# A change to a kernel

A Trainium2 kernel in raw Bass. Each change is traced through the code before it is run; then its result is given, and at the end why.

## The inputs

From the reference program:

~~~python
kernel_name = 'mk_gnn_resnorm_d1_gnn_r8_658456'
_drawn_inputs = setup_inputs
def setup_inputs(seed: int=0):
    np.random.seed(seed)
    _w = jnp.asarray
    def _rec_inputs():
        import jax
        import jax.numpy as jnp
        _gk = jax.random.key(seed)
        x = -0.0005121 + 1.001 * jax.random.normal(jax.random.fold_in(_gk, 1), (12500, 64), jnp.float32)
        src = jax.random.randint(jax.random.fold_in(_gk, 2), (400000,), 0, 12500, jnp.int32)
        dst = jnp.minimum((12500 * jax.random.uniform(jax.random.fold_in(_gk, 3), (400000,)) ** 2.0).astype(jnp.int32), 99999)
        _o = jnp.argsort(dst, stable=True)
        src = src[_o]
        dst = dst[_o]
        edge_attr_64 = -9.77346e-05 + 0.999888 * jax.random.normal(jax.random.fold_in(_gk, 12), (400000, 64), jnp.float32)
        return (x, src, dst, edge_attr_64)
    x, src, dst, edge_attr_64 = _rec_inputs()
    def _L0_gnn_setup():
        import jax, jax.numpy as jnp
        import numpy as np
        N_NODES = 6250
        N_EDGES = 100000
        NDIM_IN = 64
        EDIM = 64
        NDIM_OUT = 64
        key = jax.random.key(seed)
        ks = jax.random.split(key, 8)
        def xav(k, shape):
            fan_in, fan_out = (shape[0], shape[-1])
            std = np.sqrt(2.0) * np.sqrt(2.0 / (fan_in + fan_out))
            return jax.random.normal(k, shape, dtype=jnp.float32) * std
        return {'nfeats': jax.random.normal(ks[0], (N_NODES, NDIM_IN), dtype=jnp.float32), 'efeats': jax.random.normal(ks[1], (N_EDGES, EDIM), dtype=jnp.float32), 'W_ne': xav(ks[2], (NDIM_IN + EDIM, NDIM_OUT)), 'W_attn': xav(ks[3], (2 * NDIM_IN + EDIM, 1)), 'b_attn': jnp.zeros((1,), dtype=jnp.float32), 'W_out': xav(ks[4], (NDIM_IN + NDIM_OUT, NDIM_OUT)), 'src': jax.random.randint(ks[5], (N_EDGES,), 0, N_NODES, dtype=jnp.int64 if jax.config.jax_enable_x64 else jnp.int32), 'dst': jax.random.randint(ks[6], (N_EDGES,), 0, N_NODES, dtype=jnp.int64 if jax.config.jax_enable_x64 else jnp.int32)}
    _L0_gnn_all = _L0_gnn_setup()
    _L0_gnn_in = {k: v for k, v in _L0_gnn_all.items() if k in ('W_ne', 'W_attn', 'b_attn', 'W_out')}
    del _L0_gnn_all
    return {'x': x, 'src': src, 'dst': dst, 'edge_attr_64': edge_attr_64, 'L0_gnn_W_ne': _L0_gnn_in['W_ne'], 'L0_gnn_W_attn': _L0_gnn_in['W_attn'], 'L0_gnn_b_attn': _L0_gnn_in['b_attn'], 'L0_gnn_W_out': _L0_gnn_in['W_out']}
def setup_inputs(seed=0):
    import zlib
    import numpy as np
    out = dict(_drawn_inputs(seed))
    spreads = {}
    factors = {}
    for name, (base, spread) in spreads.items():
        noise = np.random.default_rng([zlib.crc32(name.encode()), seed]).standard_normal(out[name].shape)
        drawn = base * np.exp(spread * noise) if base else spread * noise
        out[name] = jnp.asarray(drawn.astype(out[name].dtype))
    for name, factor in factors.items():
        out[name] = (out[name] * factor).astype(out[name].dtype)
    return out
~~~

## The kernel

This version passes the check below. Parts that the changes do not touch are left out, as marked.

~~~python
from contextlib import ExitStack
import concourse.bass as bass
from concourse import mybir
F32 = mybir.dt.float32
I32 = mybir.dt.int32
U32 = mybir.dt.uint32
ALU = mybir.AluOpType
ACT = mybir.ActivationFunctionType
AX = mybir.AxisListType.X
AXY = mybir.AxisListType.XY
P = 128
J = 8
ST = P * J
RING = 10
LAG = 2
LEAD = 3
AHEAD = 3
F = 64
XW = F + 1
LEADIN = 15
EF_AT = 529
ONE_PAST = EF_AT + 8 * F
SLOT = 1056
AW = 2 * XW
SLOPE = 0.01
EPS = 1e-5
FAR = 2.0 ** 48
UNSEEN = 1e24
KEEP = 1e30
TINY = 1e-30
CB = 14
BACK = 6
WIDE = 28
def graph_attention(nc, x, src, dst, ef, w_ne, w_att, b_att, w_out, out):
    N, E = x.shape[0], src.shape[0]
    NB = -(-N // P)
    NL = N - (NB - 1) * P
    NT = -(-E // ST)
    JL = (E - (NT - 1) * ST) // P
    TURNS = (NT - 1) // RING
    PAIRS = NB // 2
    YT = YS = 7
    TC = -(-NT // P)
    EVENTS = (TURNS - YT) * RING // 2
    LAST = NB - BACK
    GROUP = RING // 2
    assert NT + 3 * EVENTS + GROUP + 1 <= J * 2 * F and 2 * RING + GROUP + 2 < WIDE
    assert TURNS * RING == NT - 1 and JL * P + (NT - 1) * ST == E and 4 < JL < J
    assert E >= ST and 4 < BACK <= 8 and 0 < LAST and TURNS > YT + 2
    assert YT * YS == PAIRS and 2 * PAIRS == NB and YS <= RING and YT < TURNS - 1
    chunks = [(b, min(CB, NB - b)) for b in range(0, NB, CB)]
    ctx = ExitStack()
    with ctx:
        def sb(name, shape, dt=F32):
            return ctx.enter_context(nc.sbuf_tensor(name, shape, dt))
        def ps(name, shape, dt=F32):
            return ctx.enter_context(nc.psum_tensor(name, shape, dt))
        def sem(name):
            return ctx.enter_context(nc.semaphore(name))
        bounds_i = nc.dram_tensor("bounds_i", (TC * P, 2), I32, kind="Internal").ap()
        bounds_f = nc.dram_tensor("bounds_f", (TC * P, 2), F32, kind="Internal").ap()
        scores = nc.dram_tensor("scores", (2, ST), F32, kind="Internal").ap()
# ... lines 63 to 80 left out
        accv = acc[:, :].rearrange("p (b f) -> p b f", f=AW)
        node = sb("node", [P, NB + 1, 3])
        V = sb("V", [P, LEADIN + RING * SLOT + (J - 1) * XW + 2 * (EF_AT - J + 1) - SLOT])
# ... lines 84 to 91 left out
        turns = trip[:, :].rearrange("a (k w) -> a k w", w=WIDE)
        lowf = sb("lowf", [P, NT, 2])
        nidbias = sb("nidbias", [P, NT])
        half = sb("half", [P, NT, 2])
# ... lines 96 to 128 left out
        firsts = prod[0:1, 0:NT]
        ones = prod[0:1, NT:NT + EVENTS]
        reach = prod[0:1, NT + EVENTS:NT + 2 * EVENTS]
        order = prod[0:1, NT + 2 * EVENTS:NT + 3 * EVENTS + GROUP + 1]
# ... lines 133 to 140 left out
        psS = ps("psS", [P, ST])
        psT = ps("psT", [P, 2, 512])
        psG = ps("psG", [P, 512])
# ... lines 144 to 185 left out
        merged = sem("merged")
# ... lines 187 to 194 left out
        added = sem("added")
        rescaled = sem("rescaled")
# ... lines 197 to 199 left out
        table = sem("table")
        zs_ready = sem("zs_ready")
        z_turned = sem("z_turned")
        z_copied = sem("z_copied")
# ... lines 204 to 211 left out
        fin_q = sem("fin_q")
        std_ready = sem("std_ready")
        rs_ready = sem("rs_ready")
        scaled = sem("scaled")
        rows_out = [sem(f"rows_out{q}") for q in range(GROUP)]
# ... lines 217 to 223 left out
        def freed(s, k):
            return k + (1 if s == RING - 1 else 0)
        block = ctx.enter_context(nc.Block())
        def edge_rows(dram, t):
            return dram[bass.ds(t * ST, ST)] if not isinstance(t, int) else dram[t * ST:(t + 1) * ST]
        @block.sync
        def _(sp):
            full = NT - 1
            def load_src(t, s):
                sp.dma_start(srcs[:, s, :], edge_rows(src, t).rearrange("(p j) -> p j", j=J).bitcast(U32)).then_inc(idx_in[s], 16)
            def load_ef(t, s):
                sp.dma_start(Ve[:, s, :, :], (ef[bass.ds(t * ST, ST), :]).rearrange("(p j) f -> p j f", j=J)).then_inc(ef_in[s], 16)
            def load_dst(t, r):
                sp.dma_start(dbc[:, r, :], edge_rows(dst, t).rearrange("(a e) -> a e", a=1).broadcast_to((P, ST))).then_inc(d_in[r], 16)
            def store_scores(n, r):
                sp.wait_ge(u_done, n + 1)
                sp.dma_start(scores[r, :].rearrange("(p j) -> p j", j=J), u[:, r, :]).then_inc(u_out, 16)
            def spread_scores(n, r):
                sp.wait_ge(u_out, 16 * n + 16)
                sp.dma_start(ubc[:, r, :], scores[r:r + 1, :].broadcast_to((P, ST))).then_inc(u_in[r], 16)
# ... lines 244 to 265 left out
            sp.dma_start(turns[:, TURNS, 0:2], bounds_i[NT - 1:NT, :]).then_inc(trip_in, 16)
            sp.dma_start(lowf[:, :, :], bounds_f[0:NT, :].rearrange("t k -> (t k)").rearrange("(a b) -> a b", a=1).broadcast_to((P, NT * 2)).rearrange("p (t k) -> p t k", k=2)).then_inc(lowf_in, 16)
            for n in range(2):
                store_scores(n, n)
# ... lines 270 to 276 left out
            def step(k, s):
                t, n, r = RING * k + s, RING * k + (s - RING + LEAD), (s + LEAD) % 2
                store_scores(n, r)
                load_dst(n, r)
                spread_scores(n, r)
                if not isinstance(k, int) or s + AHEAD < RING:
                    ahead = (s + AHEAD) % RING
                    sp.wait_ge(h_in[ahead], 16 * J * (k + (1 if s + AHEAD >= RING else 0)))
                    load_src(t + AHEAD, ahead)
                sp.wait_ge(v_free[s], freed(s, k))
                load_ef(t, s)
            for s in range(AHEAD):
                sp.wait_ge(h_in[s], 16 * J)
                load_src(RING + s, s)
            blocks = [sp.alloc_register(f"block_sp{q}") for q in range(GROUP)]
            def finished(k):
                at = WIDE * (k - 2) + 2 * RING
                sp.load(blocks, trip[0:1, bass.ds(at, GROUP)] if not isinstance(k, int) else trip[0:1, at:at + GROUP])
            def store_rows(k, q):
                m = k - YT - 2
                at = sp.snap(blocks[q], min_val=0, max_val=NB - 3)
                sp.wait_ge(rows_out[q - 1], 16 * (m + 3) if q else 16 * (m + 2))
                sp.wait_ge(scaled, m + 2)
                sp.dma_start(out[bass.ds(at * P, P), :], ro[:, q, :]).then_inc(rows_out[q], 16)
            with sp.Fori(1, YT + 2) as k:
                for s in range(RING):
                    step(k, s)
            sp.wait_ge(table, 1)
            with sp.Fori(YT + 2, TURNS - 1) as k:
                finished(k)
                for s in range(RING):
                    step(k, s)
                    if 3 <= s < 3 + GROUP:
                        store_rows(k, s - 3)
            finished(TURNS - 1)
            for s in range(RING):
                if s == RING - AHEAD:
                    sp.wait_ge(h_in[0], 16 * J * TURNS)
                    sp.dma_start(srcs[:, 0, 0:JL], src[full * ST:E].rearrange("(p j) -> p j", j=JL).bitcast(U32)).then_inc(idx_in[0], 16)
                step(TURNS - 1, s)
                if 3 <= s < 3 + GROUP:
                    store_rows(TURNS - 1, s - 3)
            finished(TURNS)
            for s in range(RING - LEAD):
# ... lines 321 to 326 left out
                if s == 0:
                    sp.wait_ge(v_free[0], TURNS)
                    sp.dma_start(Ve[:, 0, 0:JL, :], ef[full * ST:E, :].rearrange("(p j) f -> p j f", j=JL)).then_inc(ef_in[0], 16)
            sp.wait_ge(u_done, full + 1)
            sp.dma_start(scores[full % 2, 0:JL * P].rearrange("(p j) -> p j", j=JL), u[:, full % 2, 0:JL]).then_inc(u_out, 16)
            sp.wait_ge(dnone_set, 1)
            sp.dma_start(dbc[:, full % 2, 0:JL * P], dst[full * ST:E].rearrange("(a e) -> a e", a=1).broadcast_to((P, JL * P))).then_inc(d_in[full % 2], 16)
            sp.dma_start(dbc[:, full % 2, JL * P:ST], dnone[:, :]).then_inc(d_in[full % 2], 16)
            spread_scores(full, full % 2)
            finished(TURNS + 1)
            for q in range(GROUP - 1):
                store_rows(TURNS + 1, q)
            for q in range(GROUP):
                sp.wait_ge(rows_out[q], 16 * (TURNS - YT) + (32 if q < GROUP - 1 else 16))
            sp.wait_ge(back_rows, 1)
            sp.dma_start(out[LAST * P:(NB - 1) * P, :].rearrange("(b p) f -> p b f", p=P), y0[:, LAST:NB - 1, :]).then_inc(out_done, 16)
            sp.dma_start(out[(NB - 1) * P:N, :], y0[0:NL, NB - 1, :]).then_inc(out_done, 16)
            sp.wait_ge(out_done, 32)
        @block.gpsimd
        def _(pool):
# ... lines 347 to 355 left out
            def gather(s, n):
                for j in range(n):
                    nc.gpsimd.indirect_dma_start(Vx[:, s, j, 1:XW], None, x[:, :],
                                                 bass.IndirectOffsetOnAxis(ap=srcs[:, s, j:j + 1], axis=0)).then_inc(h_in[s], 16)
            for s in range(RING):
                pool.wait_ge(idx_in[s], 16)
# ... lines 362 to 379 left out
        def _(act):
# ... lines 381 to 406 left out
            def y_pair(n):
                act.wait_ge(y_ready, n + 2)
                nc.scalar.copy(xsT[:, :], xT_y)
                nc.scalar.copy(y1[:, bass.ds(2 * n, 2), :].rearrange("p b f -> p (b f)"), y_out).then_inc(y_copied, 1)
            def x_pair(n):
                nc.scalar.copy(xs[:, :], xt[:, bass.ds(2 * n, 2), :].rearrange("p b f -> p (b f)")).then_inc(xs_ready, 1)
# ... lines 413 to 416 left out
            def weights_out(i):
                act.wait_ge(turned, g)
                nc.scalar.copy(pT[:, i, :], psT[:, i, :]).then_inc(pt[i], 1)
            def supertile(k, s, ahead):
                t = RING * k + s
                windows = act.snap(coming[s], min_val=1, max_val=NB)
                if ahead:
                    act.wait_ge(d_in[s % 2], 16 * (RING // 2 * k + s // 2) + 16)
                else:
                    act.wait_ge(d_in[s % 2], 16 * (t // 2) + 32)
                with act.Fori(0, windows) as w:
                    act.wait_ge(lowf_in, 16)
                    if ahead:
                        nc.scalar.activation(nbias[:, :], nidbias[:, bass.ds(t, 1)], ACT.Identity, bias=wshift[:, bass.ds(w, 1)]).then_inc(nbias_done, 1)
                    else:
                        here = act.snap(at_block, min_val=0, max_val=NB - 1)
                        nc.scalar.activation(nbias[:, :], nidlast[:, :], ACT.Identity, bias=wshift[:, bass.ds(here, 1)]).then_inc(nbias_done, 1)
                    act.wait_ge(nbias_done, g)
                    nc.scalar.activation(psS[:, :], dbc[:, s % 2, :], ACT.Square, bias=nbias[:, 0:1], scale=FAR).then_inc(sq_done, 1)
                    weights_out(0)
                    weights_out(1)
                    if not ahead:
                        act.wait_ge(z_turned, late)
                        nc.scalar.copy(zTs[:, :], zT_ps).then_inc(z_copied, 1)
                        for q in range(GROUP - 1):
                            act.wait_ge(rows_out[q], 16 * (TURNS - YT) + 32)
                        act.wait_ge(scaled, late_rows)
                        rows = act.snap(of_block, min_val=0, max_val=NB - 3)
                        act.dma_start(out[bass.ds(rows * P, P), :], ro[:, GROUP - 1, :]).then_inc(late_out, 16)
                        act.reg_add(late_rows, late_rows, 1)
                        act.reg_add(sent, sent, 16)
                    act.wait_ge(nn_done, g)
                    nc.scalar.activation(ebias[:, :], wnode[:, :], ACT.Identity, bias=nn[:, 0:1], scale=-1.0).then_inc(ebias_done, 1)
                    act.wait_ge(ebias_done, g)
                    nc.scalar.activation(psE[:, :], um[:, :], ACT.Exp, bias=ebias[:, 1:2], scale=SLOPE)
                    nc.scalar.activation(zb[:, :], um[:, :], ACT.Exp, bias=ebias[:, 0:1]).then_inc(e_done, 1)
                    act.wait_ge(rescaled, g)
                    nc.scalar.activation(alpha[:, :], half[:, bass.ds(t, 1), :].rearrange("p a k -> p (a k)"), ACT.Exp, scale=ebias[:, 2:3]).then_inc(alpha_done, 1)
                    if not ahead:
                        act.reg_add(of_block, at_block, -BACK)
                        act.reg_alu(of_block, of_block, 0, ALU.max)
                        act.reg_add(at_block, at_block, 1)
                        act.wait_ge(fin_q, late_var)
                        nc.scalar.activation(fs[:, GROUP - 1:GROUP], fv[:, GROUP - 1:GROUP], ACT.Sqrt, bias=epsv[:, 0:1], scale=1.0 / F).then_inc(std_ready, 1)
                        act.reg_add(late_var, late_var, 1)
                        act.reg_add(late, late, 1)
                    act.reg_add(g, g, 1)
            def counts(k):
                act.load(coming, trip[0:1, bass.ds(WIDE * k, 2 * RING)].rearrange("a (t k) -> a t k", k=2)[:, :, 1])
            act.wait_ge(trip_in, 32)
            act.wait_ge(node_set, 1)
            with act.Fori(0, YT) as k:
                counts(k)
                for s in range(RING):
# ... lines 471 to 473 left out
                    if s < YS:
                        y_pair(YS * k + s)
            def deviations(n, q, m):
                act.wait_ge(fin_q, n)
                nc.scalar.activation(fs[:, q:q + m], fv[:, q:q + m], ACT.Sqrt, bias=epsv[:, 0:1], scale=1.0 / F).then_inc(std_ready, 1)
                nc.scalar.activation(junk[:, :], epsv[:, :], ACT.Exp)
            act.wait_ge(table, 1)
            with act.Fori(YT, TURNS) as k:
                counts(k)
                for s in range(RING):
                    supertile(k, s, True)
                    if s % 2:
                        act.wait_ge(z_turned, GROUP * (k - YT) + s // 2 + 2)
                        nc.scalar.copy(zTs[:, :], zT_ps).then_inc(z_copied, 1)
                    if s == 1:
                        deviations(k - YT + 1, 0, GROUP)
            act.wait_ge(z_done, EVENTS + 1)
            act.wait_ge(y_ready, PAIRS + 2)
            nc.scalar.copy(y1[:, NB:NB + 2, :].rearrange("p b f -> p (b f)"), y_out).then_inc(y_copied, 1)
            deviations(TURNS - YT + 1, 0, GROUP)
            at_block, late, late_rows, late_var, of_block, sent = (act.alloc_register(n) for n in ("at_block", "late_act", "late_rows", "late_var", "of_block_act", "sent"))
            act.reg_mov(sent, 16)
            act.wait_ge(table, 1)
            act.load([at_block, coming[0]], ends[0:1, 0:2])
            act.load([of_block], trip[0:1, WIDE * (TURNS - 1) + 2 * RING + GROUP - 1:WIDE * (TURNS - 1) + 2 * RING + GROUP])
            act.reg_mov(late, EVENTS + 2)
            act.reg_mov(late_rows, TURNS - YT + 2)
            act.reg_mov(late_var, TURNS - YT + 2)
            act.wait_ge(rows_out[GROUP - 1], 16 * (TURNS - YT) + 16)
            supertile(TURNS, 0, False)
            weights_out(0)
            weights_out(1)
            act.wait_ge(scaled, late_rows)
            rows = act.snap(of_block, min_val=0, max_val=NB - 3)
            act.dma_start(out[bass.ds(rows * P, P), :], ro[:, GROUP - 1, :]).then_inc(late_out, 16)
            act.reg_add(sent, sent, 16)
            act.wait_ge(back_turned, 1)
            nc.scalar.copy(pT[:, 0, :], psT[:, 0, :])
            nc.scalar.copy(pT[:, 1, 0:(BACK - 4) * P], psT[:, 1, 0:(BACK - 4) * P]).then_inc(back_copied, 1)
            act.wait_ge(late_out, sent)
            act.wait_ge(back_var, 1)
            nc.scalar.activation(fs[:, :], fv[:, :], ACT.Sqrt, bias=epsv[:, 0:1], scale=1.0 / F).then_inc(back_std, 1)
        @block.vector
        def _(dve):
            steps = [0]
            def step(ins):
                steps[0] += 1
                ins.then_inc(dve_step, 1)
                dve.wait_ge(dve_step, steps[0])
# ... lines 523 to 541 left out
            def dot(b, n, w, dest):
                step(nc.vector.tensor_tensor(prod[:, 0:n * F].rearrange("p (b f) -> p b f", f=F), xt[:, b:b + n, 0:F],
                                             wa[:, w * F:(w + 1) * F].unsqueeze(1).broadcast_to((P, n, F)), ALU.mult))
                return nc.vector.tensor_reduce(dest, prod[:, 0:n * F].rearrange("p (b f) -> p b f", f=F), AX, ALU.add)
# ... lines 546 to 570 left out
            def edge_product(s):
                for k, rows in enumerate((Vx[:, s, :, 1:XW], Ve[:, s, :, :])):
                    last = nc.vector.tensor_tensor(prod[:, k * J * F:(k + 1) * J * F].rearrange("p (j f) -> p j f", f=F), rows,
                                                   wa_v[:, k:k + 1, :].broadcast_to((P, J, F)), ALU.mult)
                return last
            def edge_score(i):
                return nc.vector.tensor_reduce(u[:, i, :], prod[:, :].rearrange("p (k j f) -> p j k f", k=2, f=F), AXY, ALU.add)
# ... lines 578 to 620 left out
            coming_block = [dve.alloc_register(f"coming_block{i}") for i in range(RING)]
            coming_count = [dve.alloc_register(f"coming_count{i}") for i in range(RING)]
            dve.reg_mov(g, 1)
            for i in range(LAG + 1):
                dve.reg_mov(tile_of[i], 0)
                dve.reg_mov(block_of[i], 0)
            shares = psS[:, 0:2 * AW].rearrange("p (k w) -> p k w", k=2)
            def offsets():
                return (dve.snap(block_of[0], min_val=0, max_val=NB - 1), dve.snap(tile_of[2], min_val=0, max_val=NT - 1),
                        dve.snap(block_of[2], min_val=0, max_val=NB - 1), dve.snap(block_of[1], min_val=0, max_val=NB - 1))
            def weigh():
                dve.wait_ge(e_done, g)
                nc.vector.tensor_tensor(e1[:, :], zb[:, :], psE[:, :], ALU.max).then_inc(mx_done, 1)
            def share_out(tb):
                dve.wait_ge(turned, g)
                nc.vector.tensor_tensor(shares, psG[:, 0:AW].unsqueeze(1).broadcast_to((P, 2, AW)),
                                        half[:, bass.ds(tb, 1), :].rearrange("p a k -> p (a k)").unsqueeze(2).broadcast_to((P, 2, AW)), ALU.mult).then_inc(merged, 1)
            def merge(bb):
                dve.wait_ge(merged, g)
                nc.vector.tensor_tensor(accv[:, bass.ds(bb, 2), :], accv[:, bass.ds(bb, 2), :], shares, ALU.add).then_inc(added, 1)
            def rescale(bb):
                dve.wait_ge(added, g)
                nc.vector.tensor_tensor(accv[:, bass.ds(bb, 2), :], accv[:, bass.ds(bb, 2), :], alpha[:, :].unsqueeze(2).broadcast_to((P, 2, AW)), ALU.mult).then_inc(rescaled, 1)
            def pass_on():
                for i in range(LAG, 0, -1):
                    dve.reg_mov(tile_of[i], tile_of[i - 1])
                    dve.reg_mov(block_of[i], block_of[i - 1])
                dve.reg_add(block_of[0], block_of[0], 1)
                dve.reg_add(g, g, 1)
# ... lines 650 to 659 left out
            def prepare(f):
                b = bass.ds(f, 1)
                dve.wait_ge(z_turned, fp)
                dve.wait_ge(fin_r, fe)
                dve.wait_ge(rescaled, settled)
                nc.vector.tensor_scalar(fl[:, 0:1], accv[:, b, 0], TINY, None, ALU.max).then_inc(fin_l, 1)
                dve.wait_ge(fin_l, fp)
                nc.vector.reciprocal(fl[:, 0:1], fl[:, 0:1]).then_inc(fin_rl, 1)
                dve.wait_ge(fin_rl, fp)
                nc.vector.tensor_scalar(zs[:, :], accv[:, b, 1:1 + 2 * F].rearrange("p b f -> p (b f)"), fl[:, 0:1], None, ALU.mult).then_inc(zs_ready, 1)
                dve.reg_add(fp, fp, 1)
            def finish_block(f, q, product):
                b = bass.ds(f, 1)
                dve.wait_ge(z_done, product)
                nc.vector.tensor_tensor(zs[:, 0:F], z_out, y0[:, b, :].rearrange("p b f -> p (b f)"), ALU.add).then_inc(fin_y, 1)
                dve.wait_ge(fin_y, fe)
                nc.vector.scalar_tensor_tensor(fout[:, q, :], zs[:, 0:F], 0.0, xt[:, b, :].rearrange("p b f -> p (b f)"), ALU.max, ALU.add).then_inc(fin_r, 1)
                dve.reg_add(fe, fe, 1)
            def fold(q, n):
                squares = prod[:, 0:n * F].rearrange("p (b f) -> p b f", f=F)
                dve.wait_ge(fin_r, fe)
                nc.vector.tensor_reduce(fm[:, q:q + n], fout[:, q:q + n, :], AX, ALU.add).then_inc(fin_m, 1)
                dve.wait_ge(fin_m, ff)
                nc.vector.scalar_tensor_tensor(ro[:, q:q + n, :], fm[:, q:q + n].unsqueeze(2).broadcast_to((P, n, F)), -1.0 / F, fout[:, q:q + n, :], ALU.mult, ALU.add).then_inc(fin_c, 1)
                dve.wait_ge(fin_c, ff)
                nc.vector.tensor_tensor(squares, ro[:, q:q + n, :], ro[:, q:q + n, :], ALU.mult).then_inc(fin_s, 1)
                dve.wait_ge(fin_s, ff)
                nc.vector.tensor_reduce(fv[:, q:q + n], squares, AX, ALU.add).then_inc(fin_q, 1)
                dve.reg_add(ff, ff, 1)
            def finish_one(k, q):
                dve.wait_ge(y_ready, PAIRS + 2)
                dve.wait_ge(y_copied, PAIRS + 1)
                dve.wait_ge(z_turned, fp)
                finish_block(dve.snap(finish[q], min_val=0, max_val=NB - 3), q, fe)
            def scale(q, n):
                nc.vector.reciprocal(rs[:, q:q + n], fs[:, q:q + n]).then_inc(rs_ready, 1)
                dve.wait_ge(rs_ready, fd)
                nc.vector.tensor_tensor(ro[:, q:q + n, :], ro[:, q:q + n, :], rs[:, q:q + n].unsqueeze(2).broadcast_to((P, n, F)), ALU.mult).then_inc(scaled, 1)
                dve.reg_add(fd, fd, 1)
            def fold_group(k):
                for q in range(GROUP):
                    dve.wait_ge(rows_out[q], 16 * (k - YT + 1))
                fold(0, GROUP)
            def scale_late():
                dve.wait_ge(std_ready, late_std)
                scale(GROUP - 1, 1)
                dve.reg_add(late_std, late_std, 1)
            def tabulate():
                step(nc.vector.tensor_copy(firsts[:, 0:NT - 1].rearrange("a (k t) -> a k t", t=RING), turns[:, 0:TURNS, 0:2 * RING:2]))
                step(nc.vector.tensor_copy(firsts[:, NT - 1:NT], turns[:, TURNS, 0:1]))
                d = 1
                while d < NT:
                    step(nc.vector.tensor_tensor(firsts[:, 0:NT - d], firsts[:, 0:NT - d], firsts[:, d:NT], ALU.min))
                    d *= 2
                step(nc.vector.memset(ones[:, :], 1.0))
                step(nc.vector.memset(order[:, :], 0.0))
                step(nc.vector.tensor_scalar(reach[:, :], firsts[:, RING * YT:RING * YT + 2 * EVENTS:2], float(NB - 3), None, ALU.min))
                step(nc.vector.tensor_tensor_scan(final[:, :], ones[:, :], reach[:, :], 0.0, ALU.add, ALU.min))
                for j in range(GROUP + 2):
                    step(nc.vector.tensor_copy(turns[:, YT:TURNS, 2 * RING + j], order[:, j:j + EVENTS:GROUP]))
                step(nc.vector.tensor_copy(ends_f[:, 1:2], turns[:, TURNS, 0:1]))
                step(nc.vector.tensor_scalar(ends_f[:, 0:1], final[:, EVENTS - 3:EVENTS - 2], float(BACK - 2), ends_f[:, 1:2], ALU.add, ALU.min))
                step(nc.vector.tensor_scalar(ends_f[:, 1:2], ends_f[:, 0:1], -1.0, float(NB), ALU.mult, ALU.add))
                step(nc.vector.tensor_copy(ends[:, :], ends_f[:, :]))
                dve.sem_inc(table, 1)
            def supertile(k, s, left, y_steps=None, finishing=False):
# ... lines 726 to 731 left out
                with dve.Fori(0, coming_count[s]):
# ... lines 733 to 739 left out
                    nc.vector.tensor_tensor(picked[:, :, :], node[:, bass.ds(b, 2), :],
                                            half[:, ts, :].rearrange("p a k -> p (a k)").unsqueeze(2).broadcast_to((P, 2, 3)), ALU.mult).then_inc(wn0, 1)
                    dve.wait_ge(wn0, g)
                    nc.vector.tensor_tensor(wnode[:, :], picked[:, 0, :], picked[:, 1, :], ALU.add)
# ... lines 744 to 748 left out
                    dve.wait_ge(cmax_done, g)
                    nc.vector.scalar_tensor_tensor(bounds[:, :], slopes[:, :], cmax[:, 0:1], wnode[:, :], ALU.mult, ALU.add).then_inc(bounds_done, 1)
                    dve.wait_ge(bounds_done, g)
                    nc.vector.tensor_reduce(nn[:, :], bounds[:, :], AX, ALU.min).then_inc(nn_done, 1)
                    dve.wait_ge(nn_done, g)
                    nc.vector.scalar_tensor_tensor(node[:, bass.ds(b, 2), 2], keep[:, ts, :].rearrange("p a k -> p (a k)"), nn[:, 0:1], node[:, bass.ds(b, 2), 2],
                                                   ALU.add, ALU.min).then_inc(node_set, 1)
                    share_out(tb)
                    merge(bb)
                    rescale(bb1)
                    if left == 0 or finishing and s % 2 == 1:
                        dve.reg_mov(settled, g)
                    pass_on()
                    if left == 0:
                        finish_block(dve.snap(of_block, min_val=0, max_val=LAST - 1), GROUP - 1, product)
# ... lines 764 to 767 left out
                        dve.reg_add(at_block, at_block, 1)
                        dve.reg_add(of_block, at_block, -BACK)
                        dve.reg_alu(of_block, of_block, 0, ALU.max)
                if finishing and s == 0:
                    fold_group(k)
                if finishing and s == 3:
                    dve.wait_ge(std_ready, k - YT + 1)
                    scale(0, GROUP)
                if finishing and s % 2 == 0:
                    finish_one(k, s // 2)
                if finishing and s == 0:
                    dve.wait_ge(fin_q, k - YT + 1)
                if finishing and s % 2 == 1:
                    prepare(dve.snap(finish[s // 2 + 2], min_val=0, max_val=NB - 3))
                if left >= 2:
                    done = t + 3 if isinstance(t, int) else produced
                    dve.wait_ge(ef_in[s2], 16 * k2 + 16)
                    if not isinstance(t, int):
                        dve.reg_mov(produced, t + 3)
                    dve.wait_ge(h_in[s2], 16 * J * k2 + 16 * (J if left != 2 else JL))
                    if y_steps is not None:
                        dve.wait_ge(y_ready, y_steps + 1)
# ... lines 790 to 792 left out
                    dve.wait_ge(u_done, done)
            def counts(k, more=()):
                n = 2 * RING + len(more)
                dve.load([r for pair in zip(coming_block, coming_count) for r in pair] + list(more),
                         trip[0:1, bass.ds(WIDE * k, n)] if not isinstance(k, int) else trip[0:1, WIDE * k:WIDE * k + n])
            with dve.Fori(0, YT) as k:
                counts(k)
                for s in range(RING):
                    supertile(k, s, RING, YS * k + min(s, YS))
            tabulate()
            with dve.Fori(YT, TURNS - 1) as k:
                counts(k, finish)
                for s in range(RING):
                    supertile(k, s, RING, PAIRS + 1 if s == 0 else None, True)
            counts(TURNS - 1, finish)
            for s in range(RING):
                supertile(TURNS - 1, s, RING - s, None, True)
            dve.sem_inc(prod_done, 1)
            dve.wait_ge(y_copied, PAIRS + 2)
            fold_group(TURNS)
            dve.wait_ge(std_ready, TURNS - YT + 1)
            scale(0, GROUP - 1)
            at_block, of_block, late, late_std, product = (dve.alloc_register(n) for n in ("at_block_dve", "of_block_dve", "late_dve", "late_std", "product"))
            dve.load([coming_block[0], coming_count[0]], ends[0:1, 0:2])
            dve.sem_inc(late_out, 16)
            dve.reg_mov(late, 32)
            dve.reg_mov(late_std, TURNS - YT + 1)
            dve.reg_mov(product, EVENTS + 2)
            dve.reg_mov(at_block, coming_block[0])
            dve.reg_add(of_block, at_block, -BACK)
            dve.reg_alu(of_block, of_block, 0, ALU.max)
            supertile(TURNS, 0, 0)
            b, tb, bb, bb1 = offsets()
            weigh()
            dve.wait_ge(alpha_done, g)
            share_out(tb)
            merge(bb)
            rescale(bb1)
            pass_on()
            b, tb, bb, bb1 = offsets()
            share_out(tb)
            merge(bb)
            dve.wait_ge(added, g)
            dve.sem_inc(all_merged, 1)
            scale_late()
            rows = y0[:, LAST:NB, :]
            def wide(a):
                return a[:, :].rearrange("p (b f) -> p b f", f=F)
            def spread(a):
                return a[:, :].unsqueeze(2).broadcast_to((P, BACK, F))
# ... lines 843 to 850 left out
            step(nc.vector.tensor_tensor(wide(fy), rows, rows, ALU.mult))
            nc.vector.tensor_reduce(fv[:, :], wide(fy), AX, ALU.add).then_inc(back_var, 1)
            dve.wait_ge(back_std, 1)
            step(nc.vector.reciprocal(rs[:, :], fs[:, :]))
            nc.vector.tensor_tensor(rows, rows, spread(rs), ALU.mult).then_inc(back_rows, 1)
        @block.tensor
        def _(pe):
            pe.wait_ge(pool_step, 2)
            pe.wait_ge(w_in, 16 * 6)
            nc.tensor.transpose(psG[0:F, 0:P], wne[:, :], ident[:, :]).then_inc(wt_ready, 1)
            pe.wait_ge(wt_copied, 1)
            nc.tensor.matmul(psG[:, P:P + F], wneT[:, :], wo_z[:, :], start=True, stop=True).then_inc(wz_ready, 1)
            def y_turn():
                nc.tensor.transpose(xT_y, xs[:, :], ident[:, :])
            def y_multiply():
                return nc.tensor.matmul(y_out, xsT[:, :], wo_xx[:, :], start=True, stop=True)
            def y_pair(n):
                pe.wait_ge(xs_ready, n + 1)
                pe.wait_ge(y_copied, n + 1)
                y_turn()
                y_multiply().then_inc(y_ready, 1)
# ... lines 872 to 875 left out
            def turn(i, n):
                for j in range(4 * i, min(n, 4 * i + 4)):
                    last = nc.tensor.transpose(psT[:, i, (j - 4 * i) * P:(j - 4 * i + 1) * P],
                                               e1[:, 0:n * P].rearrange("q (p j) -> q j p", j=n)[:, j, :], ident[:, :])
                return last
            def multiply(i, s, n):
                for j in range(4 * i, min(n, 4 * i + 4)):
                    last = nc.tensor.matmul(psG[:, 0:AW], pT[:, i, (j - 4 * i) * P:(j - 4 * i + 1) * P],
                                            V[:, LEADIN + s * SLOT + XW * j:LEADIN + s * SLOT + XW * j + 2 * (EF_AT - j)].rearrange("p (k w) -> p k w", k=2)[:, :, 0:XW],
                                            start=(j == 0), stop=(j == n - 1))
                return last
            def counts(k):
                pe.load(coming, trip[0:1, bass.ds(WIDE * k, 2 * RING)].rearrange("a (t k) -> a t k", k=2)[:, :, 1])
            def window(s, n):
                pe.wait_ge(mx_done, g)
                turn(0, n)
                turn(1, n).then_inc(turned, 1)
                pe.wait_ge(merged, g)
                pe.wait_ge(pt[0], g)
                multiply(0, s, n)
                pe.wait_ge(pt[1], g)
                multiply(1, s, n)
                pe.reg_add(g, g, 1)
            def z_multiply():
                return nc.tensor.matmul(z_out, zTs[:, :], wz[:, :], start=True, stop=True)
            def z_turn():
                return nc.tensor.transpose(zT_ps, zs[:, :], ident[:, :])
            def z_step(k, q):
                pe.wait_ge(prod_done, RING * k + 2 * q + 4)
                pe.wait_ge(z_copied, GROUP * (k - YT) + q + 1)
                z_multiply().then_inc(z_done, 1)
                pe.wait_ge(zs_ready, GROUP * (k - YT) + q + 1)
                z_turn().then_inc(z_turned, 1)
            def supertile(t, s, ahead):
                with pe.Fori(0, coming[s]):
                    if not ahead:
                        pe.wait_ge(zs_ready, late)
                        z_turn().then_inc(z_turned, 1)
                        pe.reg_add(late, late, 1)
                        pe.wait_ge(z_copied, late)
                        z_multiply().then_inc(z_done, 1)
                    window(s, J if ahead else JL)
                if not isinstance(t, int):
                    pe.sem_inc(v_free[(s - 1) % RING], 1)
            pe.wait_ge(trip_in, 32)
            with pe.Fori(0, YT) as k:
                counts(k)
                for s in range(RING):
                    if s < YS:
                        pe.wait_ge(prod_done, RING * k + s + 3)
                        y_pair(YS * k + s)
                    supertile(RING * k + s, s, True)
            pe.wait_ge(y_copied, PAIRS + 1)
            pe.wait_ge(prod_done, RING * YT + 2)
            y_multiply().then_inc(y_ready, 1)
            pe.wait_ge(table, 1)
            with pe.Fori(YT, TURNS) as k:
                counts(k)
                for s in range(RING):
                    if s % 2:
                        z_step(k, s // 2)
                    supertile(RING * k + s, s, True)
            late = pe.alloc_register("late_pe")
            pe.load(coming[0:1], ends[0:1, 1:2])
            pe.reg_mov(late, EVENTS + 1)
            supertile(NT - 1, 0, False)
            nc.tensor.transpose(psT[:, 0, 0:P], ident[:, :], ident[:, :]).then_inc(turned, 1)
            pe.wait_ge(all_merged, 1)
            for j in range(BACK):
                last = nc.tensor.transpose(psT[:, j // 4, (j % 4) * P:(j % 4 + 1) * P], accv[:, LAST + j, 1:1 + 2 * F], ident[:, :])
# ... lines 946 to 950 left out
_INS = ['x', 'src', 'dst', 'edge_attr_64', 'L0_gnn_W_ne', 'L0_gnn_W_attn', 'L0_gnn_b_attn', 'L0_gnn_W_out']
_OUTS = [((12500, 64), 'float32')]
def kernel(**inputs):
# ... lines 954 to 959 left out
    for name in _INS:
        a = _np.ascontiguousarray(inputs[name])
        arrays[f"in_{name}_dram"] = a
        args.append(nc.dram_tensor(f"in_{name}_dram", a.shape, _mybir.dt.from_np(a.dtype), kind="ExternalInput").ap())
    for i, (shape, dtype) in enumerate(_OUTS):
        dt = _mybir.dt.from_np(_np.dtype(dtype))
        args.append(nc.dram_tensor(f"out_{i}_dram", shape, dt, kind="ExternalOutput").ap())
# ... lines 967 to 970 left out
~~~

## The check

Each version is built for the chip and then run in the instruction-level simulator with its race detector on. The run must end, and the outputs must be finite and agree with the reference within bounds. A version can fail by a data race, a semaphore race, a deadlock, NaN or inf, wrong values, a read of memory that it has not written, or a refusal by the build. The simulator fills memory that was never written with NaN and refuses most reads of bytes that still belong to an earlier tile. The race detector takes semaphore waits and drains, with what follows from them, as order. Queue order serves between TensorE's matmuls and transposes, except in the row-tile case below; on another engine it does not order a compute instruction's write after an earlier compute instruction's read, whatever the distance. It also counts as data races, when nothing orders them, two engines on one PSUM bank and 32-partition quadrant, reads included; two matmuls from different row tiles of one tiling mode into one bank and quadrant; and two Pool instructions in which different Q7 cores both read or both write the same 16 partitions, the cores being counted from each operand's start partition. A wait on an engine's compute instruction covers its earlier compute instructions. Most reads of SBUF or PSUM bytes last written under another tensor's name are refused, padding included.

## Change 1, to the kernel above

~~~diff
--- before.py
+++ after.py
@@ -41,12 +41,13 @@
     PAIRS = NB // 2
     YT = YS = 7
     TC = -(-NT // P)
-    EVENTS = (TURNS - YT) * RING // 2
+    EV = TURNS + (-NB // (RING // 2))
+    EVENTS = (TURNS - EV) * RING // 2
     LAST = NB - BACK
     GROUP = RING // 2
     assert NT + 3 * EVENTS + GROUP + 1 <= J * 2 * F and 2 * RING + GROUP + 2 < WIDE
     assert TURNS * RING == NT - 1 and JL * P + (NT - 1) * ST == E and 4 < JL < J
-    assert E >= ST and 4 < BACK <= 8 and 0 < LAST and TURNS > YT + 2
+    assert E >= ST and 4 < BACK <= 8 and 0 < LAST and TURNS > EV + 2 and EV > YT + 1
     assert YT * YS == PAIRS and 2 * PAIRS == NB and YS <= RING and YT < TURNS - 1
     chunks = [(b, min(CB, NB - b)) for b in range(0, NB, CB)]
     ctx = ExitStack()
@@ -293,16 +294,16 @@
                 at = WIDE * (k - 2) + 2 * RING
                 sp.load(blocks, trip[0:1, bass.ds(at, GROUP)] if not isinstance(k, int) else trip[0:1, at:at + GROUP])
             def store_rows(k, q):
-                m = k - YT - 2
+                m = k - EV - 2
                 at = sp.snap(blocks[q], min_val=0, max_val=NB - 3)
                 sp.wait_ge(rows_out[q - 1], 16 * (m + 3) if q else 16 * (m + 2))
                 sp.wait_ge(scaled, m + 2)
                 sp.dma_start(out[bass.ds(at * P, P), :], ro[:, q, :]).then_inc(rows_out[q], 16)
-            with sp.Fori(1, YT + 2) as k:
+            with sp.Fori(1, EV + 2) as k:
                 for s in range(RING):
                     step(k, s)
             sp.wait_ge(table, 1)
-            with sp.Fori(YT + 2, TURNS - 1) as k:
+            with sp.Fori(EV + 2, TURNS - 1) as k:
                 finished(k)
                 for s in range(RING):
                     step(k, s)
@@ -337,7 +338,7 @@
             for q in range(GROUP - 1):
                 store_rows(TURNS + 1, q)
             for q in range(GROUP):
-                sp.wait_ge(rows_out[q], 16 * (TURNS - YT) + (32 if q < GROUP - 1 else 16))
+                sp.wait_ge(rows_out[q], 16 * (TURNS - EV) + (32 if q < GROUP - 1 else 16))
             sp.wait_ge(back_rows, 1)
             sp.dma_start(out[LAST * P:(NB - 1) * P, :].rearrange("(b p) f -> p b f", p=P), y0[:, LAST:NB - 1, :]).then_inc(out_done, 16)
             sp.dma_start(out[(NB - 1) * P:N, :], y0[0:NL, NB - 1, :]).then_inc(out_done, 16)
@@ -439,7 +440,7 @@
                         act.wait_ge(z_turned, late)
                         nc.scalar.copy(zTs[:, :], zT_ps).then_inc(z_copied, 1)
                         for q in range(GROUP - 1):
-                            act.wait_ge(rows_out[q], 16 * (TURNS - YT) + 32)
+                            act.wait_ge(rows_out[q], 16 * (TURNS - EV) + 32)
                         act.wait_ge(scaled, late_rows)
                         rows = act.snap(of_block, min_val=0, max_val=NB - 3)
                         act.dma_start(out[bass.ds(rows * P, P), :], ro[:, GROUP - 1, :]).then_inc(late_out, 16)
@@ -477,29 +478,32 @@
                 act.wait_ge(fin_q, n)
                 nc.scalar.activation(fs[:, q:q + m], fv[:, q:q + m], ACT.Sqrt, bias=epsv[:, 0:1], scale=1.0 / F).then_inc(std_ready, 1)
                 nc.scalar.activation(junk[:, :], epsv[:, :], ACT.Exp)
-            act.wait_ge(table, 1)
-            with act.Fori(YT, TURNS) as k:
+            with act.Fori(YT, EV) as k:
+                counts(k)
+                for s in range(RING):
+                    supertile(k, s, True)
+            with act.Fori(EV, TURNS) as k:
                 counts(k)
                 for s in range(RING):
                     supertile(k, s, True)
                     if s % 2:
-                        act.wait_ge(z_turned, GROUP * (k - YT) + s // 2 + 2)
+                        act.wait_ge(z_turned, GROUP * (k - EV) + s // 2 + 2)
                         nc.scalar.copy(zTs[:, :], zT_ps).then_inc(z_copied, 1)
                     if s == 1:
-                        deviations(k - YT + 1, 0, GROUP)
+                        deviations(k - EV + 1, 0, GROUP)
             act.wait_ge(z_done, EVENTS + 1)
             act.wait_ge(y_ready, PAIRS + 2)
             nc.scalar.copy(y1[:, NB:NB + 2, :].rearrange("p b f -> p (b f)"), y_out).then_inc(y_copied, 1)
-            deviations(TURNS - YT + 1, 0, GROUP)
+            deviations(TURNS - EV + 1, 0, GROUP)
             at_block, late, late_rows, late_var, of_block, sent = (act.alloc_register(n) for n in ("at_block", "late_act", "late_rows", "late_var", "of_block_act", "sent"))
             act.reg_mov(sent, 16)
             act.wait_ge(table, 1)
             act.load([at_block, coming[0]], ends[0:1, 0:2])
             act.load([of_block], trip[0:1, WIDE * (TURNS - 1) + 2 * RING + GROUP - 1:WIDE * (TURNS - 1) + 2 * RING + GROUP])
             act.reg_mov(late, EVENTS + 2)
-            act.reg_mov(late_rows, TURNS - YT + 2)
-            act.reg_mov(late_var, TURNS - YT + 2)
-            act.wait_ge(rows_out[GROUP - 1], 16 * (TURNS - YT) + 16)
+            act.reg_mov(late_rows, TURNS - EV + 2)
+            act.reg_mov(late_var, TURNS - EV + 2)
+            act.wait_ge(rows_out[GROUP - 1], 16 * (TURNS - EV) + 16)
             supertile(TURNS, 0, False)
             weights_out(0)
             weights_out(1)
@@ -624,22 +628,23 @@
             for i in range(LAG + 1):
                 dve.reg_mov(tile_of[i], 0)
                 dve.reg_mov(block_of[i], 0)
-            shares = psS[:, 0:2 * AW].rearrange("p (k w) -> p k w", k=2)
             def offsets():
                 return (dve.snap(block_of[0], min_val=0, max_val=NB - 1), dve.snap(tile_of[2], min_val=0, max_val=NT - 1),
                         dve.snap(block_of[2], min_val=0, max_val=NB - 1), dve.snap(block_of[1], min_val=0, max_val=NB - 1))
             def weigh():
                 dve.wait_ge(e_done, g)
                 nc.vector.tensor_tensor(e1[:, :], zb[:, :], psE[:, :], ALU.max).then_inc(mx_done, 1)
-            def share_out(tb):
+            def merge(tb, bb, k):
+                b = bass.ds(bb + k, 1)
+                return nc.vector.scalar_tensor_tensor(accv[:, b, :].rearrange("p b f -> p (b f)"), psG[:, 0:AW], half[:, bass.ds(tb, 1), k],
+                                                      accv[:, b, :].rearrange("p b f -> p (b f)"), ALU.mult, ALU.add)
+            def merge_both(tb, bb):
                 dve.wait_ge(turned, g)
-                nc.vector.tensor_tensor(shares, psG[:, 0:AW].unsqueeze(1).broadcast_to((P, 2, AW)),
-                                        half[:, bass.ds(tb, 1), :].rearrange("p a k -> p (a k)").unsqueeze(2).broadcast_to((P, 2, AW)), ALU.mult).then_inc(merged, 1)
-            def merge(bb):
-                dve.wait_ge(merged, g)
-                nc.vector.tensor_tensor(accv[:, bass.ds(bb, 2), :], accv[:, bass.ds(bb, 2), :], shares, ALU.add).then_inc(added, 1)
+                merge(tb, bb, 0).then_inc(added, 1)
+                merge(tb, bb, 1).then_inc(merged, 1)
             def rescale(bb):
                 dve.wait_ge(added, g)
+                dve.wait_ge(merged, g)
                 nc.vector.tensor_tensor(accv[:, bass.ds(bb, 2), :], accv[:, bass.ds(bb, 2), :], alpha[:, :].unsqueeze(2).broadcast_to((P, 2, AW)), ALU.mult).then_inc(rescaled, 1)
             def pass_on():
                 for i in range(LAG, 0, -1):
@@ -698,7 +703,7 @@
                 dve.reg_add(fd, fd, 1)
             def fold_group(k):
                 for q in range(GROUP):
-                    dve.wait_ge(rows_out[q], 16 * (k - YT + 1))
+                    dve.wait_ge(rows_out[q], 16 * (k - EV + 1))
                 fold(0, GROUP)
             def scale_late():
                 dve.wait_ge(std_ready, late_std)
@@ -713,10 +718,10 @@
                     d *= 2
                 step(nc.vector.memset(ones[:, :], 1.0))
                 step(nc.vector.memset(order[:, :], 0.0))
-                step(nc.vector.tensor_scalar(reach[:, :], firsts[:, RING * YT:RING * YT + 2 * EVENTS:2], float(NB - 3), None, ALU.min))
+                step(nc.vector.tensor_scalar(reach[:, :], firsts[:, RING * EV:RING * EV + 2 * EVENTS:2], float(NB - 3), None, ALU.min))
                 step(nc.vector.tensor_tensor_scan(final[:, :], ones[:, :], reach[:, :], 0.0, ALU.add, ALU.min))
                 for j in range(GROUP + 2):
-                    step(nc.vector.tensor_copy(turns[:, YT:TURNS, 2 * RING + j], order[:, j:j + EVENTS:GROUP]))
+                    step(nc.vector.tensor_copy(turns[:, EV:TURNS, 2 * RING + j], order[:, j:j + EVENTS:GROUP]))
                 step(nc.vector.tensor_copy(ends_f[:, 1:2], turns[:, TURNS, 0:1]))
                 step(nc.vector.tensor_scalar(ends_f[:, 0:1], final[:, EVENTS - 3:EVENTS - 2], float(BACK - 2), ends_f[:, 1:2], ALU.add, ALU.min))
                 step(nc.vector.tensor_scalar(ends_f[:, 1:2], ends_f[:, 0:1], -1.0, float(NB), ALU.mult, ALU.add))
@@ -753,8 +758,7 @@
                     dve.wait_ge(nn_done, g)
                     nc.vector.scalar_tensor_tensor(node[:, bass.ds(b, 2), 2], keep[:, ts, :].rearrange("p a k -> p (a k)"), nn[:, 0:1], node[:, bass.ds(b, 2), 2],
                                                    ALU.add, ALU.min).then_inc(node_set, 1)
-                    share_out(tb)
-                    merge(bb)
+                    merge_both(tb, bb)
                     rescale(bb1)
                     if left == 0 or finishing and s % 2 == 1:
                         dve.reg_mov(settled, g)
@@ -771,12 +775,12 @@
                 if finishing and s == 0:
                     fold_group(k)
                 if finishing and s == 3:
-                    dve.wait_ge(std_ready, k - YT + 1)
+                    dve.wait_ge(std_ready, k - EV + 1)
                     scale(0, GROUP)
                 if finishing and s % 2 == 0:
                     finish_one(k, s // 2)
                 if finishing and s == 0:
-                    dve.wait_ge(fin_q, k - YT + 1)
+                    dve.wait_ge(fin_q, k - EV + 1)
                 if finishing and s % 2 == 1:
                     prepare(dve.snap(finish[s // 2 + 2], min_val=0, max_val=NB - 3))
                 if left >= 2:
@@ -799,24 +803,28 @@
                 counts(k)
                 for s in range(RING):
                     supertile(k, s, RING, YS * k + min(s, YS))
+            with dve.Fori(YT, EV) as k:
+                counts(k)
+                for s in range(RING):
+                    supertile(k, s, RING, PAIRS + 1 if s == 0 else None)
             tabulate()
-            with dve.Fori(YT, TURNS - 1) as k:
+            with dve.Fori(EV, TURNS - 1) as k:
                 counts(k, finish)
                 for s in range(RING):
-                    supertile(k, s, RING, PAIRS + 1 if s == 0 else None, True)
+                    supertile(k, s, RING, None, True)
             counts(TURNS - 1, finish)
             for s in range(RING):
                 supertile(TURNS - 1, s, RING - s, None, True)
             dve.sem_inc(prod_done, 1)
             dve.wait_ge(y_copied, PAIRS + 2)
             fold_group(TURNS)
-            dve.wait_ge(std_ready, TURNS - YT + 1)
+            dve.wait_ge(std_ready, TURNS - EV + 1)
             scale(0, GROUP - 1)
             at_block, of_block, late, late_std, product = (dve.alloc_register(n) for n in ("at_block_dve", "of_block_dve", "late_dve", "late_std", "product"))
             dve.load([coming_block[0], coming_count[0]], ends[0:1, 0:2])
             dve.sem_inc(late_out, 16)
             dve.reg_mov(late, 32)
-            dve.reg_mov(late_std, TURNS - YT + 1)
+            dve.reg_mov(late_std, TURNS - EV + 1)
             dve.reg_mov(product, EVENTS + 2)
             dve.reg_mov(at_block, coming_block[0])
             dve.reg_add(of_block, at_block, -BACK)
@@ -825,14 +833,13 @@
             b, tb, bb, bb1 = offsets()
             weigh()
             dve.wait_ge(alpha_done, g)
-            share_out(tb)
-            merge(bb)
+            merge_both(tb, bb)
             rescale(bb1)
             pass_on()
             b, tb, bb, bb1 = offsets()
-            share_out(tb)
-            merge(bb)
+            merge_both(tb, bb)
             dve.wait_ge(added, g)
+            dve.wait_ge(merged, g)
             dve.sem_inc(all_merged, 1)
             scale_late()
             rows = y0[:, LAST:NB, :]
@@ -902,9 +909,9 @@
                 return nc.tensor.transpose(zT_ps, zs[:, :], ident[:, :])
             def z_step(k, q):
                 pe.wait_ge(prod_done, RING * k + 2 * q + 4)
-                pe.wait_ge(z_copied, GROUP * (k - YT) + q + 1)
+                pe.wait_ge(z_copied, GROUP * (k - EV) + q + 1)
                 z_multiply().then_inc(z_done, 1)
-                pe.wait_ge(zs_ready, GROUP * (k - YT) + q + 1)
+                pe.wait_ge(zs_ready, GROUP * (k - EV) + q + 1)
                 z_turn().then_inc(z_turned, 1)
             def supertile(t, s, ahead):
                 with pe.Fori(0, coming[s]):
@@ -929,7 +936,11 @@
             pe.wait_ge(prod_done, RING * YT + 2)
             y_multiply().then_inc(y_ready, 1)
             pe.wait_ge(table, 1)
-            with pe.Fori(YT, TURNS) as k:
+            with pe.Fori(YT, EV) as k:
+                counts(k)
+                for s in range(RING):
+                    supertile(RING * k + s, s, True)
+            with pe.Fori(EV, TURNS) as k:
                 counts(k)
                 for s in range(RING):
                     if s % 2:
~~~

### Trace

1. Hunks in order, without judgement.
- Constants: `EV = TURNS + (-NB // (RING // 2))`; `EVENTS` now counts from `EV`; new assertions on `EV`.
- SP: `store_rows`, both `Fori` bounds and the final `rows_out` waits move from `YT` to `EV`.
- ACT: `act.wait_ge(table, 1)` before the second loop goes. The loop splits into `Fori(YT, EV)` and `Fori(EV, TURNS)`; thresholds on `z_turned`, `fin_q`, `scaled`, `rows_out` move.
- DVE helpers: `shares` in `psS` disappears. `share_out` and `merge` become two `scalar_tensor_tensor` from `psG` into `accv`; `added` and `merged` change meaning.
- DVE `fold_group`, `tabulate`, `supertile`: `YT` becomes `EV`, and `merge_both` is called.
- DVE loops: a `Fori(YT, EV)` without finishing is put before `tabulate()`.
- DVE tail: `merge_both` twice, with an extra `merged` wait.
- PE: `z_step` thresholds move. The loop splits into `Fori(YT, EV)` and `Fori(EV, TURNS)`, both below `pe.wait_ge(table, 1)`.

2. Constants. E = 400000 and ST = 1024 give NT = 391, TURNS = 39. N = 12500 gives NB = 98. `-98 // 5` is -20, so EV = 19 and EVENTS = 20 * 10 // 2 = 100 (160 before). The assertions hold: 39 > 21 and 19 > 8; 391 + 300 + 6 = 697, not above 1024. So the new middle loop covers turns 7 to 18, twelve turns, and is not empty.

3. Table slices. `firsts[:, 190:390:2]` has 100 entries inside 391. `order[:, j:j + 100:5]` gives 20 per j, and `turns[:, 19:39, 20 + j]` has 20. `order` has 100 + 6 columns, and the largest index, 6 + 95 = 101, fits. Shapes agree.

4. New merge operands. `psG[:, 0:AW]` is the only tensor input in PSUM; `half[:, bass.ds(tb, 1), k]` is a [P, 1] pointer scalar in SBUF, and the other tensor is `accv` in SBUF. The Trainium skill's PSUM page allows VectorE one tensor input from PSUM, and pointer scalars do not count. `psG` is written by PE matmuls, and `dve.wait_ge(turned, g)` precedes the reads. Both inputs are legal.

5. Does PE overwrite `psG` too early? PE's `window` waits `pe.wait_ge(merged, g)` before `multiply(0, s, n)`. `merged` is raised by the second merge, and a wait on it covers the earlier merge on the same engine by the check's rule. Both reads of `psG` are covered.

6. Does the first merge follow the previous `rescale` on `accv`? The old `merge(bb)` waited on `merged`, raised by an instruction queued after that `rescale`, and this wait goes with the removed block. `merge_both` waits only for `turned`. ACT waits `act.wait_ge(rescaled, g)` before raising `alpha_done`, so an order may reach DVE through ACT, but the waits at the top of the DVE loop body lie in the partly omitted lines of `supertile`. This stays open and no race is asserted.

7. Who raises `table`? Only `dve.sem_inc(table, 1)` at the end of `tabulate()`. Its waiters after the change are SP after `Fori(1, EV + 2)`, ACT before the last `ends` load, and PE before `Fori(YT, EV)`. Previously DVE called `tabulate()` straight after turn 6, so PE's wait could be met before any window of turn 7 was needed.

8. The new DVE order is turns 0 to 6, then turns 7 to 18, then `tabulate()`. Question: can DVE complete turn 7 while PE waits for `table`? Each window on DVE runs `merge_both`, whose first line is `dve.wait_ge(turned, g)`. The producer of `turned` is `turn(1, n).then_inc(turned, 1)` inside PE's `window`, which runs once per window in `supertile`.

9. Count by windows. Let G be the windows in turns 0 to 6. PE runs G of them in `Fori(0, YT)`. The tail shows the lag: after all windows DVE performs two further `merge_both` calls, while PE adds just one extra `turned` with the dummy transpose. DVE's `g` begins at 1 and its last merge is at total + 2, so one further increment must come from an omitted line. With that one, `turned` reaches G + 1 when PE leaves turn 6.

10. DVE trips. At g = G + 1, the first window of turn 7, `turned` can reach G + 1, so DVE may pass. At g = G + 2 the wait needs the increment of PE's first window in turn 7. That window sits inside `pe.Fori(YT, EV)`, below `pe.wait_ge(table, 1)`. Each supertile has at least one window (`min_val=1` on ACT's count), so ten supertiles in turn 7 certainly reach g = G + 2. Without the offset of one, DVE would stop one window earlier.

11. Can PE get past another way? PE first waits `y_copied` for PAIRS + 1 = 50 and `prod_done` for 72, then sends `y_multiply`, then needs `table` at 1. DVE cannot reach `tabulate()` before turns 7 to 18 are complete, which is at least 120 windows. PE therefore waits for DVE's `table`, and DVE waits for PE's `turned`. The order of instructions within each engine closes the cycle; no schedule avoids it.

12. Correction to any hope from ACT: its `table` wait was removed, so ACT enters turn 7, but `weights_out` waits `act.wait_ge(turned, g)` and cannot raise `turned`. SP waits `table` later, after turn 20, and supplies none. No other line raises it.

13. Remaining places. SP's `store_rows` uses m = k - EV - 2, which starts at 0 for k = 21, matching its loop. ACT's `z_turned` threshold at k = 19, s = 1 is 2, and PE's first `z_step` needs `z_copied` 1. These have moved consistently, but they belong to turns that are never reached.

14. Weighing. The possible order gap at the first merge (step 6) is unproven. The circular wait between PE's `table` and DVE's `turned` is certain, and would be met at the start of turn 7. The forecast is that the run stops there.

Verdict before the run: it deadlocks (chance of passing: 3 in 100).

### Result

The version deadlocked.

~~~text
DeadlockException: Deadlock detected!
simulate(): machine quiescent with 10 timeline(s) still parked — deadlock:
  Core 0: PE waits for DVE, DVE waits for PE.
  The program has branches, so an instruction said to be still to come may never run.
  Core 0: PE is stuck at I-9228 (RegisterMove, just before kernel.py:895): table (Sem195) is 0 and must be >= 1. DVE I-5917 (EventSemaphore, just after kernel.py:728) would add 1, but comes 275 instructions after I-10282, where DVE is stuck.
  Core 0: DVE is stuck at I-10282 (FusedRegOps, just before kernel.py:639): turned (Sem178) is 71 and must be >= 72. PE I-9254 (Matmult, kernel.py:885) would add 1, but comes 13 instructions after I-9228, where PE is stuck; 21 more instructions would add to it.
  Core 0: SP is stuck at I-9988 (FusedRegOps, just before kernel.py:236): v_free9 (Sem174) is 7 and must be >= 8. PE I-9269 (EventSemaphore, just before kernel.py:885) would add 1, but comes 25 instructions after I-9228, where PE is stuck; 1 more instruction would add to it.
  Core 0: PL is stuck at I-1607 (RegisterMove, just before kernel.py:359): v_free9 (Sem174) is 
~~~

## Trying a fix

Step 11 found it: PE waits for `table`, 0 of 1, above turns 7 to 18; DVE waits for `turned`, 71 of 72. PE must wait below them. Step 6's gap is also real in the tail: the second `merge_both` follows `rescale(bb1)` on the same blocks, unwaited.

~~~diff
--- before.py
+++ after.py
@@ -836,4 +836,5 @@
             merge_both(tb, bb)
             rescale(bb1)
+            dve.wait_ge(rescaled, g)
             pass_on()
             b, tb, bb, bb1 = offsets()
@@ -936,9 +937,9 @@
             pe.wait_ge(prod_done, RING * YT + 2)
             y_multiply().then_inc(y_ready, 1)
-            pe.wait_ge(table, 1)
             with pe.Fori(YT, EV) as k:
                 counts(k)
                 for s in range(RING):
                     supertile(RING * k + s, s, True)
+            pe.wait_ge(table, 1)
             with pe.Fori(EV, TURNS) as k:
                 counts(k)
~~~

PE can now supply every window of turns 7 to 18, so DVE reaches `tabulate()`, and `ends` is still read after `table`. The added tail wait comes before `g` advances, where `rescaled` should equal `g`, as `settled` also assumes. In the loop the first merge is likely ordered through ACT, by a wait in left-out lines. A race there, or in the later finishing turns never yet run, is the remaining risk. Chance of passing: 82 in 100.

The patched version passed the check.

The run confirms that the moved `table` wait clears the deadlock and that the turns behind it pass; no chip run was made. The patch cures the cycle and keeps the change. Of what `tabulate()` writes, PE loads only `ends`, since `counts(k)` reads the first `2 * RING` columns of a row, so a `table` wait directly before the `ends` load would serve as well. Whether the earlier place orders anything more in practice rests on left-out lines. The tail wait was not tested alone, and its count, like the loop's order through ACT, rests on left-out lines.

## Why change 1 failed

The deciding rule, from the code and the message, is that a wait may not stand ahead of the increments its own producer needs. The kernel before the change had the same PE wait, but `tabulate()` came right after turn 6. A chip would hang too: the hang page of the Trainium skill names unsatisfiable semaphore waits as a cause.

The trace in hindsight. The forecast was right. Steps 7 to 11 decided it and hold. Step 9 inferred the start offset, since that line is left out; 71 after seventy supertiles agrees with it if each has one window.

Step 6 stayed open, as the loop's waits are partly left out. By the printed lines its gap exists in the tail: the second `merge_both` updates the blocks that `rescale(bb1)` just wrote, after waiting only for `turned`. The removed block's wait on `merged`, raised by `share_out` behind that `rescale`, used to cover it. The patched version adds `dve.wait_ge(rescaled, g)`. The deadlock came first, and no run reached the new tail without this wait, so no run showed the race.

To carry over. When a one-time step such as `tabulate()` is moved later in one engine's program, recheck each engine's wait on its semaphore: nothing that engine must produce for the earlier loop may stand behind it.
